# A change to a kernel

A Trainium2 kernel in raw Bass. Each change is traced through the code before it is run; then its result is given, and at the end why.

## The inputs

From the reference program:

~~~python
kernel_name = 'mk_prb_d1_jaxref_r4_eef77a'
_drawn_inputs = setup_inputs
def setup_inputs(seed: int=0):
    np.random.seed(seed)
    _w = jnp.asarray
    def _L0_attn_setup():
        import jax, jax.numpy as jnp
        import numpy as np
        B, T, D, H = (2, 512, 256, 16)
        DH = D // H
        ROPE_BASE = 10000.0
        def _rope(Xh, cos, sin):
            x0 = Xh[..., 0::2]
            x1 = Xh[..., 1::2]
            r0 = cos * x0 - sin * x1
            r1 = sin * x0 + cos * x1
            return jnp.stack((r0, r1), axis=-1).reshape(Xh.shape)
        key = jax.random.key(seed)
        ks = jax.random.split(key, 5)
        s = 1.0 / np.sqrt(D)
        return {'X': jax.random.normal(ks[0], (B, T, D), dtype=jnp.float32), 'W_q': jax.random.normal(ks[1], (D, D), dtype=jnp.float32) * s, 'W_k': jax.random.normal(ks[2], (D, D), dtype=jnp.float32) * s, 'W_v': jax.random.normal(ks[3], (D, D), dtype=jnp.float32) * s, 'W_o': jax.random.normal(ks[4], (D, D), dtype=jnp.float32) * s}
    _L0_attn_in = _L0_attn_setup()
    def _L0_ffn_setup():
        import jax, jax.numpy as jnp
        import numpy as np
        FP8_E4M3_MAX = 448.0
        def fake_quant_fp8(t):
            amax = jnp.max(jnp.abs(t))
            scale = FP8_E4M3_MAX / jnp.maximum(amax, 1e-12)
            q = (t * scale).astype(jnp.float8_e4m3fn).astype(jnp.float32)
            return q / scale
        key = jax.random.key(seed)
        k1, k2, k3 = jax.random.split(key, 3)
        d_in, d_out = (256, 256)
        x = jax.random.normal(k1, (4, 2048, d_in), dtype=jnp.float32)
        weight = jax.random.normal(k2, (d_out, d_in), dtype=jnp.float32) * (1.0 / np.sqrt(d_in))
        bias = jax.random.normal(k3, (d_out,), dtype=jnp.float32) * 0.01
        return {'x': x, 'weight': weight, 'bias': bias}
    _L0_ffn_in = _L0_ffn_setup()
    _d = {'L0_attn_X': _L0_attn_in['X'], 'L0_attn_W_q': _L0_attn_in['W_q'], 'L0_attn_W_k': _L0_attn_in['W_k'], 'L0_attn_W_v': _L0_attn_in['W_v'], 'L0_attn_W_o': _L0_attn_in['W_o'], 'L0_ffn_weight': _L0_ffn_in['weight'], 'L0_ffn_bias': _L0_ffn_in['bias']}
    _x0 = _d['L0_attn_X']
    _d['L0_attn_X'] = jax.random.normal(jax.random.fold_in(jax.random.key(seed), 1), (8, 512, 256), dtype=_x0.dtype)
    del _x0
    return _d
def setup_inputs(seed=0):
    import zlib
    import numpy as np
    out = dict(_drawn_inputs(seed))
    spreads = {}
    factors = {'L0_ffn_bias': 8.0}
    for name, (base, spread) in spreads.items():
        noise = np.random.default_rng([zlib.crc32(name.encode()), seed]).standard_normal(out[name].shape)
        drawn = base * np.exp(spread * noise) if base else spread * noise
        out[name] = jnp.asarray(drawn.astype(out[name].dtype))
    for name, factor in factors.items():
        out[name] = (out[name] * factor).astype(out[name].dtype)
    return out
~~~

## The kernel

This version passes the check below. Parts that the changes do not touch are left out, as marked.

~~~python
from contextlib import ExitStack
import numpy as np
import concourse.bass as bass
from concourse import mybir
F32 = mybir.dt.float32
BF16 = mybir.dt.bfloat16
F32R = mybir.dt.float32r
F16 = mybir.dt.float16
U32 = mybir.dt.uint32
ALU = mybir.AluOpType
ACT = mybir.ActivationFunctionType
AX = mybir.AxisListType
P = 128
NB, T, D = 8, 512, 256
H, DH = 16, 16
J = DH // 2
NQ = T // P
NC = D // P
HG = 4
NG = H // HG
SLOTS = 5 * NG
LEAD = 10
PAIR = 2 * T
SCALE = float(DH) ** -0.5
EPS = 1e-5
FP8_MAX = 448.0
NEG = -3.0e38
Q_PARTS = ((0,), (0, 1))
K_PARTS = ((0, 1), (0,))
HALF_STACK = 16 * (len(Q_PARTS) + len(K_PARTS))
ROWS = 3 * DH
HALF, HH = P // 2, H // 2
VW = DH + 1
SHIFT = 2
ONE_EXP, RANGE_EXP = 15, 4
MAX_BANKS = [[(0, 3, 0)], [(0, 0, 0), (0, 2, P)], [(1, 3, 0)], [(1, 0, 0), (1, 2, P)], [(0, 1, 0), (1, 1, 2 * P)]]
BANKS = H // 2 * len(MAX_BANKS)
ITEMS = H * NQ
ITEMS_UP_TO = [sum(len(MAX_BANKS[i % len(MAX_BANKS)]) for i in range(f + 1)) for f in range(BANKS)]
assert BANKS == 2 * SLOTS and ITEMS_UP_TO[-1] == ITEMS
OFFSETS = {("v", 0): -11, ("v", 1): -6, ("mt", 0): -4, ("mt", 1): 1, ("mt", 2): 6, ("mt", 3): 11,
           ("o", 0): 23, ("o", 1): 24, ("o", 2): 27, ("at", 0): 27, ("o", 3): 28, ("at", 1): 33,
           ("fin", 0): 39, ("fin", 1): 40, ("fin", 2): 42, ("fin", 3): 45,
           ("qk", 0): -30, ("qk", 1): -28, ("qk", 2): -25, ("qk", 3): -23}
LAST_FINS = {("fin", 0): 31, ("fin", 1): 32, ("fin", 2): 34, ("fin", 3): 35}
SPREAD = [(15, "spread", 0, 0), (17, "spread", 0, 1)]
EARLY = {("qk", 1, 0): -LEAD - 1, ("qk", 1, 1): -LEAD - 1, ("qk", 1, 2): -9, ("qk", 1, 3): -8, ("v", 0, 0): -2, ("v", 0, 1): -1}
CHAIN = {("rotate", 0): -27, ("high", 0): -24, ("low", 0): -23, ("write", 0): -21, ("rotate", 1): -21, ("high", 1): -19,
         ("low", 1): -18, ("write", 1): -16, ("read", 0, 0): -19, ("read", 0, 1): -15, ("read", 1, 0): -12,
         ("read", 1, 1): -7}
EARLY_CHAIN = {("rotate", 0): -10, ("high", 0): -9, ("low", 0): -8, ("write", 0): -7, ("rotate", 1): -7, ("high", 1): -6,
               ("low", 1): -5, ("write", 1): -4, ("read", 0, 0): -5, ("read", 0, 1): -1, ("read", 1, 0): 4,
               ("read", 1, 1): 5}
TURN_SLOT = {2: -10, 3: -8, 4: -7, 5: -6, 6: -4, 7: -3}
FILL = {slot: 6 for slot in range(-LEAD, 0)}
BUSY = {slot: 8 for slot in (0, 2, 4, 5, 7, 20, 22, 25)}
LARGEST_SLOT = (0, 2, 4, 5, 7, 8, 9, 11)
DVE_STATS, ACT_STATS = (0, 1, 2, 3, 6, 7), (4, 5)
def schedule():
    order = {key: i for i, key in enumerate(OFFSETS)}
    items = [(EARLY.get((kind, n, k), SLOTS * n + (LAST_FINS[kind, k] if (kind, n) == ("fin", NB - 2) else off)),
              order[kind, k], kind, n, k)
             for (kind, k), off in OFFSETS.items() for n in range(NB) if (kind, n) != ("qk", 0)]
    items += [(slot, len(order), kind, n, k) for slot, kind, n, k in SPREAD]
    items += [(slot, len(order), "busy", slot, count) for slot, count in BUSY.items()]
    return [(slot, kind, n, k) for slot, _, kind, n, k in sorted(items) if n < NB - 1 or kind not in ("o", "at", "fin")]
SHARED = schedule()
SHARED_BANK = {item[1:]: i % 2 for i, item in enumerate(SHARED)}
FIRST_SLOT, END_SLOT = -LEAD - 1, SLOTS * NB + 3
HALVES = 2 * SLOTS
ST_BANK = [i % 2 for i in range(HALVES)]
ST_BEFORE = [i - 2 for i in range(HALVES)]
def shared_at(slot, *kinds):
    return [item[1:] for item in SHARED if item[0] == slot and item[1] in kinds]
def exponent_slot(slot):
    n, s = divmod(slot, SLOTS)
    return (n, s) if 0 <= n < NB else None
def maximum_slot(slot):
    return exponent_slot(slot + LEAD)
def batch_at(slot, offset, first=0):
    n, rest = divmod(slot - offset, SLOTS)
    return n if rest == 0 and first <= n < NB else None
def chain_at(slot, *step):
    if slot == EARLY_CHAIN[step]:
        return 1
    return batch_at(slot, CHAIN[step], 2)
def residual_at(slot, loop, last, last_but_one=None):
    for n in range(NB):
        if slot == SLOTS * n + (last if n == NB - 1 else last_but_one or loop if n == NB - 2 else loop):
            return n
    return None
QUANT_STEPS = ("qv", "qe", "qc", "qw", "xq")
def quant_at(slot, step):
    k = QUANT_STEPS.index(step)
    first, last, loop = (25, 26, 27, 28, 30), (8, 9, 12, 13, 15), (11, 13, 14, 24, 26)
    return [n for n in range(NB) if SLOTS * n + (first if n == 0 else last if n == NB - 1 else loop)[k] == slot]
def wait_past(eng, sem, count):
    if not (isinstance(count, int) and count <= 0):
        eng.wait_ge(sem, count)
def unit_parts(u, half):
    if u < 2:
        return [(2 * u + half, 0, 0)]
    if u < 4:
        return [(2 * (u - 2) + half, 3, 0), (2 * (u - 2) + half, 1, P)]
    return [(2 * half + i, 2, 2 * P * i) for i in range(2)]
def attention_ffn_block(nc, x, wq, wk, wv, wo, wf, bias, cos, sin, out):
    with ExitStack() as ctx:
        def sb(name, shape, dt=F32):
            return ctx.enter_context(nc.sbuf_tensor(name, shape, dt))
        def pb(name, shape):
            return ctx.enter_context(nc.psum_tensor(name, shape, F32))
        def sem(name):
            return ctx.enter_context(nc.semaphore(name))
# ... lines 114 to 144 left out
        nmean = sb("nmean", [P, NB, NQ])
        half = sb("half", [P, NQ])
        rstd = sb("rstd", [P, NB, NQ])
        shift_x = sb("shift_x", [P, NB, NQ])
        sums = sb("sums", [P, len(ACT_STATS), NQ])
        squares = sb("squares", [P, len(ACT_STATS), NQ])
        unread = sb("unread", [P, NQ, D], BF16)
        amax = sb("amax", [P, NB + 1])
# ... lines 153 to 169 left out
        def xq_of(n):
            return xq[:, n % 2]
        def residual_of(n):
            return x_res[:, n % 2]
        def q_rows(n, h, rows, cols):
            lo = HALF * (h // HH)
            return q_st[lo:lo + rows, n % 2, h % HH, cols]
        def k_rows(n, h, rows, cols):
            lo = HALF * (h // HH)
            return k_st[lo:lo + rows, n % 2, h % HH, cols]
        def x_of(n):
            return xnT[:, n].rearrange("p c (u d) -> p (c u) d", d=D)
# ... lines 182 to 187 left out
        m_ps = [pb(f"m_ps{i}", [P, T]) for i in range(2)]
        shared = {item: m_ps[bank] for item, bank in SHARED_BANK.items()}
        first_ps = m_ps + s_ps[0:2]
        tail_o, tail_at = s_ps + m_ps[0:1], m_ps[1:2] + st_ps + [o_ps]
        turn_ps = (st_ps[0], o_ps)
        w_max_ps = st_ps[1]
        qk_dram = nc.dram_tensor("qk_parts", [2, 2, 2, 2, J, H, T], F16, kind="Internal").ap()
# ... lines 195 to 258 left out
        def halves(n):
            return [(0, 1), (1, 2)] if n == 0 else [(0, 2)]
        def rotate(eng, n, w):
            eng.wait_ge(roped, 4 * n + 2 * w + 2)
            wait_past(eng, low_done[w], 2 * n)
            eng.tensor_tensor(rot[:, w, 0], prod[:, w, 0], prod[:, w, 2], ALU.subtract).then_inc(rotated[w], 1)
            eng.tensor_tensor(rot[:, w, 1], prod[:, w, 1], prod[:, w, 3], ALU.add).then_inc(rotated[w], 1)
        def low(eng, n, w):
            for a, z in halves(n):
                eng.wait_ge(rotated[w], 2 * n + z)
                eng.wait_ge(hi_done[w], 2 * n + z)
                eng.tensor_tensor(parts[:, w, 1, a:z, :], rot[:, w, a:z], parts[:, w, 0, a:z, :],
                                  ALU.subtract).then_inc(low_done[w], z - a)
        block = ctx.enter_context(nc.Block())
        @block.sync
        def _(eng):
            def load_x(n):
                eng.dma_start(x_of(n), x[n].rearrange("(n p) d -> p n d", p=P)).then_inc(x_in[n], 16)
            def write_parts(n, w):
                eng.wait_ge(low_done[w], 2 * n + 2)
                eng.dma_start(qk_dram[n % 2, w].rearrange("t r j h n -> (j h) (t r) n"),
                              parts[:, w].rearrange("p t r n -> p (t r) n")).then_inc(parts_out[w], 16)
            def write_first(w):
                for t, (done, out_) in enumerate(((hi_done, early_out), (low_done, parts_out))):
                    eng.wait_ge(done[w], 2)
                    eng.dma_start(qk_dram[0, w].rearrange("t r j h n -> (j h) t r n")[:, t],
                                  parts[:, w, t]).then_inc(out_[w], 16)
            def read_stack(n, w, i, heads_of=None, done=None):
# ... lines 287 to 295 left out
                for run_ in runs:
                    rows = DH * len(run_)
                    eng.dma_start(dst[row:row + rows, n % 2, at, :],
                                  src[DH * run_[0]:DH * run_[0] + rows, heads_of, :]).then_inc(done, 16)
                    row += rows
            def shift_rows(n, g):
                c = NG * n + g
                eng.wait_ge(shift_done, c + 1)
                row, at = HALF * (g * HG // HH) + ROWS, g * HG % HH
                for t in range(SHIFT):
                    eng.dma_start(q_st[row + t:row + t + 1, n % 2, at:at + HG, :],
                                  shift[:, t, :]).then_inc(shift_in[c % 2], 16)
            def load_residual(n):
                wait_past(eng, y_out, 16 * (n - 1))
                eng.dma_start(residual_of(n), x[n].rearrange("(n p) d -> p n d", p=P)).then_inc(res_in, 16)
            def store(n):
                to = out[n].rearrange("(n p) d -> p n d", p=P)
                if n < NB - 1:
                    eng.wait_ge(fin_done, 4 * n + 4)
                    eng.dma_start(to, residual_of(n)).then_inc(y_out, 16)
                else:
                    for qb in range(NQ):
                        eng.wait_ge(fin_done, 4 * n + qb + 1)
                        eng.dma_start(to[:, qb, :], residual_of(n)[:, qb, :]).then_inc(y_out, 16)
# ... lines 320 to 337 left out
            for slot in range(FIRST_SLOT, END_SLOT):
                n = residual_at(slot, 20, 14)
                if n is not None:
                    load_residual(n)
                for g, off in enumerate((-3, 2, 7, 12)):
                    n = batch_at(slot, off)
                    if n is not None:
                        shift_rows(n, g)
                for w in range(2):
                    n = chain_at(slot, "write", w)
                    if n is not None:
                        write_parts(n, w)
                for i, w in ((0, 0), (0, 1), (1, 0), (1, 1)):
                    n = chain_at(slot, "read", i, w)
                    if n is not None:
                        read_stack(n, w, i)
                for n in range(NB - 1):
# ... lines 355 to 359 left out
        def _(eng):
            eng.memset(ident[:, :], 0.0).then_inc(consts, 1)
            eng.memset(half[:, :], -0.5).then_inc(consts, 1)
            eng.memset(causal[:, :], 0.0).then_inc(consts, 1)
            eng.memset(ones2[:, :], 1.0).then_inc(consts, 1)
# ... lines 365 to 369 left out
            def mean_of_sum(i):
                eng.wait_ge(ln_sum, NQ * (i + 1))
                eng.tensor_scalar(nmean[:, ACT_STATS[i], :], sums[:, i, :], -1.0 / D, None, ALU.mult).then_inc(ln_mean, 1)
            def invert(n):
                if n in ACT_STATS:
                    i = ACT_STATS.index(n)
                    eng.wait_ge(ln_square, NQ * (i + 1))
                    eng.tensor_scalar(ve[:, n, :], squares[:, i, :], 1.0 / D, EPS, ALU.mult, ALU.add).then_inc(ln_var, 1)
                    eng.wait_ge(ln_var, i + 1)
                else:
                    eng.wait_ge(ln_ve, 2 * (DVE_STATS.index(n) + 1))
                eng.tensor_tensor(rstd[:, n, :], ve[:, n, :], half[:, :], ALU.pow).then_inc(ln_rstd, 1)
                eng.wait_ge(ln_rstd, 2 * n + 1)
                eng.tensor_tensor(shift_x[:, n, :], nmean[:, n, :], rstd[:, n, :], ALU.mult).then_inc(ln_rstd, 1)
            def fill_ones(par):
                eng.memset(k_st[:, par, :, :].rearrange("p h t -> p (h t)").bitcast(F32),
                           float(np.array([2.0 ** ONE_EXP] * 2, np.float16).view(np.float32)[0])).then_inc(consts, 1)
            def split_weights(w):
                parts_of, raw = ((w_parts[0], wq_sb), (w_parts[1], wk_sb))[w]
                eng.wait_ge(w_high, w + 1)
                eng.tensor_tensor(parts_of[:, 1], raw, parts_of[:, 0].bitcast(F32), ALU.subtract).then_inc(w_split, 1)
            def split_x(n):
                eng.wait_ge(x_high, n)
                wait_past(eng, full["qk"], 4 * n if n > 1 else 0)
                eng.tensor_tensor(x_parts[:, 1], xnT[:, n], x_parts[:, 0].bitcast(F32), ALU.subtract)\
                   .then_inc(x_split, 1)
# ... lines 396 to 423 left out
            eng.wait_ge(consts, 9)
            for i in range(len(ACT_STATS)):
                mean_of_sum(i)
            eng.wait_ge(low_done[1], 2)
# ... lines 428 to 430 left out
            for slot in range(FIRST_SLOT, END_SLOT):
                at = exponent_slot(slot)
                n = batch_at(slot, -32, 2)
                if n is not None:
                    split_x(n)
                if at is not None:
                    mask(*at)
                if slot == -LEAD - 1:
# ... lines 439 to 444 left out
                for name, step, w in (("rotate", rotate, 0), ("low", low, 0), ("rotate", rotate, 1), ("low", low, 1)):
                    n = chain_at(slot, name, w)
                    if n is not None:
                        step(eng, n, w)
                if slot == 22:
# ... lines 450 to 462 left out
                n = residual_at(slot, 31, 17, 28)
                if n is not None:
                    eng.wait_ge(res_in, 16 * (n + 1))
                    eng.tensor_tensor(residual_of(n), residual_of(n),
# ... lines 467 to 469 left out
        def _(eng):
# ... lines 471 to 484 left out
            def largest(n):
                eng.wait_ge(xnT_copied, 2 * (n + 1))
                eng.tensor_reduce(amax[:, n:n + 1], x_of(n), AX.XY, ALU.max,
                                  apply_absolute_value=True).then_inc(amax_done, 1)
            def rope(n, k, bank):
                r, w = k % 2, k // 2
                eng.wait_ge(full["qk"], 4 * n + k + 1)
                if r == 0:
                    wait_past(eng, rotated[w], 2 * n)
                a, c = (prod[:, w, 0], prod[:, w, 1]) if r == 0 else (prod[:, w, 3], prod[:, w, 2])
                to_range = qk_scale[:, w:w + 1]
                eng.scalar_tensor_tensor(out=a, in0=bank[:, :], scalar=to_range, in1=cos_sb[:, :], op0=ALU.mult, op1=ALU.mult)
                eng.scalar_tensor_tensor(out=c, in0=bank[:, :], scalar=to_range, in1=sin_sb[:, :], op0=ALU.mult, op1=ALU.mult)\
                   .then_inc(roped, 1)
            def weight_step(s):
# ... lines 500 to 508 left out
                if s == 15:
                    eng.wait_ge(full["spread"], 1)
                    eng.tensor_reduce(amax_r[:, :], shared["spread", 0, 0][0:2, 0:P], AX.X, ALU.max).then_inc(wquant, 1)
                    eng.wait_ge(consts, 6)
                    eng.wait_ge(wquant, 1)
                    eng.tensor_tensor(amax_d[:, :], ident[0:2, 0:2], amax_r[:, 0:1].to_broadcast([2, 2]), ALU.mult)\
                       .then_inc(wquant, 1)
                if s == 17:
                    eng.wait_ge(full["spread"], 2)
                    eng.tensor_scalar(amax_b[:, :], shared["spread", 0, 1][:, 0:2], 1e-12, None, ALU.max)\
                       .then_inc(wquant, 1)
                    eng.wait_ge(wquant, 3)
                    eng.reciprocal(inv[:, :], amax_b[:, :]).then_inc(wquant, 1)
                    eng.tensor_scalar(unscale[:, :], shared["spread", 0, 1][:, 0:2], 1e-12, 1.0 / FP8_MAX, ALU.max, ALU.mult)\
                       .then_inc(wquant, 1)
                    eng.wait_ge(wquant, 5)
# ... lines 525 to 532 left out
                    eng.tensor_scalar(qe[:, 0:nw], qe[:, 0:nw], 2.0 ** -6, 1.5 * 2.0 ** 20, ALU.max, ALU.mult)\
                       .then_inc(wquant, 1)
            def row_max(n, f):
                pair, m = divmod(f, len(MAX_BANKS))
                at = BANKS * n + f
                eng.wait_ge(s_full, at + 1)
                if f % (BANKS // NG) == 0 and n > 0:
                    eng.wait_ge(full["mt"], NG * (n - 1) + f // (BANKS // NG) + 1)
                eng.sem_inc(max_begun)
                for h, qb, col in MAX_BANKS[m]:
                    e = (2 * pair + h) * NQ + qb
                    w = P * (qb + 1)
                    eng.tensor_tensor_reduce(scratch[:, at % 3, col:col + w], s_ps[at % 3][:, col:col + w],
                                             causal[:, T - w:T], 1.0, NEG, ALU.add, ALU.max,
                                             rowmax[:, e:e + 1]).then_inc(max_done, 1)
            def norm(n, qb, bank):
                o = bank[:, :].rearrange("p (h w) -> p h w", h=H)
                eng.wait_ge(full["o"], 4 * n + qb + 1)
                wait_past(eng, normed, 4 * n + qb)
                eng.reciprocal(rden[:, :, None], o[:, :, DH:DH + 1]).then_inc(recip_done, 1)
                eng.wait_ge(recip_done, 4 * n + qb + 1)
                if qb == 0:
                    wait_past(eng, full["at"], 2 * n)
                eng.tensor_tensor(attn[:, qb, :].rearrange("p (h w) -> p h w", h=H), o[:, :, 0:DH],
                                  rden[:, :, None].to_broadcast([P, H, DH]), ALU.mult).then_inc(normed, 1)
            def finish(n, qb, bank):
                eng.wait_ge(full["fin"], 4 * n + qb + 1)
                if qb == 0:
                    eng.wait_ge(res_done, n + 1)
                eng.scalar_tensor_tensor(out=residual_of(n)[:, qb, :], in0=bank[:, 0:D], scalar=both[:, 0:1],
                                         in1=residual_of(n)[:, qb, :], op0=ALU.mult, op1=ALU.add)\
                   .then_inc(fin_done, 1)
            def split_max(n, g, bank):
                c = NG * n + g
                rows = ITEMS // NG
                eng.wait_ge(full["mt"], c + 1)
                if c > 0:
                    eng.wait_ge(shift_in[(c - 1) % 2], 32 * ((c - 1) // 2 + 1))
                eng.tensor_scalar(shift[:, 0, :], bank[0:rows, 0:P], -2.0 ** -ONE_EXP, None, ALU.mult).then_inc(shift_hi, 1)
                eng.wait_ge(shift_hi, c + 1)
                eng.scalar_tensor_tensor(out=shift[:, 1, :], in0=bank[0:rows, 0:P], scalar=-2.0 ** -ONE_EXP,
                                         in1=shift[:, 0, :], op0=ALU.mult, op1=ALU.subtract)\
                   .then_inc(shift_done, 1)
            def weights_largest():
                eng.wait_ge(w_qk_in, 16 * 2)
                eng.tensor_reduce(w_max[:, :], prob[2][:, :].rearrange("p (w e) -> p w e", w=2), AX.X, ALU.max,
                                  apply_absolute_value=True).then_inc(w_max_done, 1)
                eng.wait_ge(consts, 6)
                eng.wait_ge(w_max_full, 1)
                eng.tensor_reduce(w_max_r[:, :], w_max_ps[0:2, 0:P], AX.X, ALU.max).then_inc(w_max_done, 1)
                eng.wait_ge(w_max_done, 2)
                eng.tensor_scalar(w_max_d[:, :], ident[0:2, 0:2], w_max_r[:, 0:1], None, ALU.mult).then_inc(w_max_done, 1)
            def weights_range():
                eng.wait_ge(w_max_full, 2)
                eng.tensor_scalar(w_exp[:, :].bitcast(U32), w_max_ps[:, 0:2].bitcast(U32), 0x7F800000, None,
                                  ALU.bitwise_and).then_inc(w_max_done, 1)
                eng.wait_ge(w_max_done, 4)
                eng.tensor_scalar(w_exp[:, :], w_exp[:, :], 2.0 ** -60, None, ALU.max).then_inc(w_max_done, 1)
                eng.wait_ge(w_max_done, 5)
                eng.reciprocal(w_inv[:, :], w_exp[:, :]).then_inc(w_max_done, 1)
                eng.tensor_scalar(exp_scale[:, :], w_exp[:, 0:1], w_exp[:, 1:2], SCALE * 4.0 ** -RANGE_EXP, ALU.mult,
                                  ALU.mult).then_inc(w_max_done, 1)
                eng.wait_ge(w_max_done, 6)
                eng.tensor_scalar(qk_scale[:, :], w_inv[:, :], 2.0 ** RANGE_EXP, None, ALU.mult).then_inc(w_max_done, 1)
                eng.wait_ge(w_max_done, 8)
            statistics(0)
            weights_largest()
            statistics(1)
            weights_range()
            eng.wait_ge(cos_in, 16 * 2)
            rope(0, 0, first_ps[0])
            rope(0, 1, first_ps[1])
            rotate(eng, 0, 0)
            rope(0, 2, first_ps[2])
            low(eng, 0, 0)
            rope(0, 3, first_ps[3])
            rotate(eng, 0, 1)
            low(eng, 0, 1)
            statistics(2, 3)
            for slot in range(FIRST_SLOT, END_SLOT):
                at = maximum_slot(slot)
                if at is not None:
                    n, s = at
                    row_max(n, 2 * s)
                    row_max(n, 2 * s + 1)
                if slot in LARGEST_SLOT:
                    largest(LARGEST_SLOT.index(slot))
                weight_step(slot)
                if slot in (-LEAD, -LEAD + 3):
                    statistics(6 if slot == -LEAD else 7)
                for kind, n, k in shared_at(slot, "qk", "o", "fin", "mt"):
                    {"qk": rope, "o": norm, "fin": finish, "mt": split_max}[kind](n, k, shared[kind, n, k])
                for n in quant_at(slot, "qe"):
                    eng.wait_ge(qv_done, n + 1)
                    eng.tensor_scalar(qe[:, :].bitcast(U32), qv[:, :].bitcast(U32), 0x7F800000, None,
                                      ALU.bitwise_and).then_inc(qe_done, 1)
                for n in quant_at(slot, "qc"):
                    eng.wait_ge(qe_done, n + 1)
                    eng.tensor_scalar(qe[:, :], qe[:, :], 2.0 ** -6, 1.5 * 2.0 ** 20, ALU.max, ALU.mult)\
                       .then_inc(qc_done, 1)
            for qb in range(NQ):
                norm(NB - 1, qb, tail_o[qb])
            for qb in range(NQ):
                finish(NB - 1, qb, tail_o[qb])
        @block.scalar
        def _(eng):
            def normalise(n):
                eng.wait_ge(ln_rstd, 2 * n + 2)
                for t in range(NQ):
                    eng.activation(x_of(n)[:, t, :], x_of(n)[:, t, :], ACT.Identity, bias=shift_x[:, n, t:t + 1],
                                   scale=rstd[:, n, t:t + 1]).then_inc(xn_done, 1)
            def add_up(i):
                eng.wait_ge(x_in[ACT_STATS[i]], 16)
                wait_past(eng, ln_sum, NQ * i)
                for t in range(NQ):
                    eng.activation(unread[:, t, :], x_of(ACT_STATS[i])[:, t, :], ACT.Identity, accum_out=sums[:, i, t:t + 1])\
                       .then_inc(ln_sum, 1)
            def add_squares(i):
                eng.wait_ge(ln_mean, i + 1)
                eng.wait_ge(ln_sum, NQ * len(ACT_STATS))
                wait_past(eng, ln_square, NQ * i)
                for t in range(NQ):
                    eng.activation(unread[:, t, :], x_of(ACT_STATS[i])[:, t, :], ACT.Square,
                                   bias=nmean[:, ACT_STATS[i], t:t + 1], accum_out=squares[:, i, t:t + 1])\
                       .then_inc(ln_square, 1)
            def copy_turned(n):
                eng.wait_ge(xn_turned, 2 * n + 2)
                for c in range(NC):
                    eng.copy(xnT[:, n, c, :], turn_ps[c][:, :]).then_inc(xnT_copied, 1)
            def high(n, w):
                wait_past(eng, parts_out[w], 16 * n)
                for a, z in halves(n):
                    eng.wait_ge(rotated[w], 2 * n + z)
                    eng.copy(parts[:, w, 0, a:z, :], rot[:, w, a:z]).then_inc(hi_done[w], z - a)
            def high_x(n):
                eng.wait_ge(xnT_copied, 2 * n + 2)
                wait_past(eng, full["qk"], 4 * n if n > 1 else 0)
                eng.copy(x_parts[:, 0], xnT[:, n]).then_inc(x_high, 1)
            def exp(n, s):
                g, u = divmod(s, 5)
                if n > 0 or g > 0:
                    eng.wait_ge(pv_done, 8 * n + 2 * (g - 1) + (1, 1, 2, 2, 2)[u])
                for half in range(2):
                    eng.wait_ge(st_full, 2 * (SLOTS * n + s) + half + 1)
                    eng.activation(prob[u][:, half * T:(half + 1) * T], st_ps[ST_BANK[2 * s + half]][:, :],
                                   ACT.Exp, scale=exp_scale[:, 0:1]).then_inc(exp_done, 1)
            def copy_v(n, i, bank):
                eng.wait_ge(full["v"], 2 * n + i + 1)
                if i == 0:
                    wait_past(eng, pv_done, 8 * (n - 1))
                eng.copy(v_sb[:, n % 2, 2 * i:2 * i + 2, :, 0:DH],
                         bank[:, :].rearrange("p (k h w) -> p k h w", k=2, h=H)).then_inc(v_copied, 1)
            def copy_heads(n, g):
                eng.wait_ge(pv_done, 8 * n + 2 * (g + 1))
                if g == 0:
                    wait_past(eng, full["o"], 4 * n)
                eng.copy(heads[:, g, :], o_ps[:, :]).then_inc(heads_copied, 1)
            def copy_at(n, i, bank):
                eng.wait_ge(full["at"], 2 * n + i + 1)
                wait_past(eng, full["fin"], 4 * (n - 1) + 2 * i + 2)
                eng.copy(attnT[:, 2 * i:2 * i + 2], bank[:, :].rearrange("p (q c n) -> p q c n", q=2, c=NC))\
                   .then_inc(at_copied, 1)
            def copy_last_at(qb, bank):
                n = NB - 1
                eng.wait_ge(full["at"], 2 * n + qb + 1)
                eng.wait_ge(full["fin"], 4 * n)
                eng.copy(attnT[:, qb], bank[:, 0:D].rearrange("p (c n) -> p c n", c=NC)).then_inc(at_copied, 1)
            nw = NC * D
            normalise(0)
            eng.wait_ge(w_qk_in, 16 * 2)
            for parts_of, raw in zip(w_parts, (wq_sb, wk_sb)):
                eng.copy(parts_of[:, 0], raw).then_inc(w_high, 1)
            copy_turned(0)
            normalise(1)
            add_up(0)
            high(0, 0)
            copy_turned(1)
            add_up(1)
            high(0, 1)
            high_x(1)
            add_squares(0)
            add_squares(1)
            normalise(2)
            normalise(3)
            for slot in range(FIRST_SLOT, END_SLOT):
                if slot == -1:
                    eng.wait_ge(w_split, 2)
                    eng.wait_ge(consts, 9)
                    eng.wait_ge(w_max_done, 8)
                n = batch_at(slot, -34, 2)
                if n is not None:
                    high_x(n)
                n = batch_at(slot, 22)
                if n is not None:
                    copy_heads(n, NG - 1)
                at = exponent_slot(slot)
                if at is not None:
                    exp(*at)
                for n in [n for n, at_slot in TURN_SLOT.items() if at_slot == slot]:
                    copy_turned(n)
                    if n + 2 < NB:
                        normalise(n + 2)
                for n, i in [(n, i) for _, n, i in shared_at(slot - 1, "v")]:
                    copy_v(n, i, shared["v", n, i])
                if slot == 19:
                    eng.wait_ge(wquant, 7)
                    eng.mul(qv[:, 0:nw], wf_sb[:, :, :].rearrange("p c n -> p (c n)"), scale[:, 1:2])\
                       .then_inc(wf_scaled, 1)
                if slot == 20:
                    eng.mul(wo_sb[:, :, :], wo_sb[:, :, :], scale[:, 0:1]).then_inc(wo_scaled, 1)
                    eng.wait_ge(wo_scaled, 1)
                    eng.mul(wo_sb[:, :, :], wo_sb[:, :, :], scale[:, 1:2]).then_inc(wo_scaled, 1)
                for n in quant_at(slot, "qv"):
                    if n == 0:
                        eng.wait_ge(wquant, 10)
                    wait_past(eng, xq_done, n)
                    eng.mul(qv[:, :].rearrange("p (c t) -> p c t", c=NC), xnT[:, n], scale[:, 0:1])\
                       .then_inc(qv_done, 1)
                for n, i in [(n, i) for _, n, i in shared_at(slot, "at")]:
                    copy_at(n, i, shared["at", n, i])
                for g in range(NG - 1):
                    n = batch_at(slot, 5 * g + 7)
                    if n is not None:
                        copy_heads(n, g)
                for w in range(2):
                    n = chain_at(slot, "high", w)
                    if n is not None:
                        high(n, w)
            for qb in range(NQ):
                copy_last_at(qb, tail_at[qb])
        @block.tensor
        def _(eng):
            eng.wait_ge(consts, 6)
            def keep_busy(count, bank=s_ps[2]):
                for _ in range(count):
                    eng.matmul(bank[:, 0:P], ident[:, :], ident[:, :], start=True, stop=True)
            def turn_rows(n):
                eng.wait_ge(xn_done, NQ * (n + 1))
                for c in range(NC):
                    wait_past(eng, xnT_copied, 2 * (n - 1) + c + 1)
                    for t in range(NQ):
                        mm = eng.transpose(turn_ps[c][:, t * P:(t + 1) * P], x_of(n)[:, t, c * P:(c + 1) * P],
                                           ident[:, :])
                    mm.then_inc(xn_turned, 1)
            def project_whole(k):
                if k == 0:
                    eng.wait_ge(w_qk_in, 16 * 2)
                    eng.wait_ge(xnT_copied, 2)
                w = (wq_sb, wk_sb)[k // 2]
                for c in range(NC):
                    mm = eng.matmul(first_ps[k][:, :], w[:, c, k % 2, :], xnT[:, 0, c, :],
                                    start=(c == 0), stop=(c == NC - 1))
                mm.then_inc(full["qk"], 1)
            def project(n, k, bank):
                eng.wait_ge(x_split, n)
                eng.wait_ge(w_split, 2)
                terms = [(wp, xp, c) for wp, xp in ((0, 0), (0, 1), (1, 0)) for c in range(NC)]
                for i, (wp, xp, c) in enumerate(terms):
                    mm = eng.matmul(bank[:, :], w_parts[k // 2][:, wp, c, k % 2, :], x_parts[:, xp, c, :],
                                    start=(i == 0), stop=(i == len(terms) - 1))
                return mm
            def attend(n, s, half, at):
                g, u = divmod(s, 5)
                i, units = 2 * s + half, unit_parts(u, half)
                if at == 0:
                    if u == 0 and half == 0:
                        c = NG * n + g
                        eng.wait_ge(shift_in[c % 2], 32 * (c // 2 + 1))
                    wait_past(eng, exp_done, HALVES * n + ST_BEFORE[i] + 1)
                j, kb, col = units[at]
                h = g * HG + j
                mm = eng.matmul(st_ps[ST_BANK[i]][:, col:col + T - kb * P],
                                k_rows(n, h, ROWS + SHIFT, slice(kb * P, (kb + 1) * P)),
                                q_rows(n, h, ROWS + SHIFT, slice(kb * P, T)), start=True, stop=True)
                if at == len(units) - 1:
                    mm.then_inc(st_full, 1)
            def compare(n, f, at):
                pair, m = divmod(f, len(MAX_BANKS))
                if at == 0:
                    if n == 0 and f in (0, BANKS // NG):
                        eng.wait_ge(first_in[f // (BANKS // NG)], HALF_STACK)
                    elif f % (BANKS // 2) == 0:
                        i = f // (BANKS // 2)
                        eng.wait_ge(stack_in[i], HALF_STACK * (n + i))
                    wait_past(eng, max_done, ITEMS * n + (ITEMS_UP_TO[f - 3] if f >= 3 else ITEMS_UP_TO[f - 3] - ITEMS))
                i, qb, col = MAX_BANKS[m][at]
                h = 2 * pair + i
                mm = eng.matmul(s_ps[(BANKS * n + f) % 3][:, col:col + (qb + 1) * P],
                                q_rows(n, h, ROWS, slice(qb * P, (qb + 1) * P)),
                                k_rows(n, h, ROWS, slice(0, (qb + 1) * P)), start=True, stop=True)
                if at == len(MAX_BANKS[m]) - 1:
                    mm.then_inc(s_full, 1)
            def scores(at, ahead):
                for half in range(2):
                    for i in range(2):
                        if at is not None and i < len(unit_parts(at[1] % 5, half)):
                            attend(*at, half, i)
                        if ahead is not None and i < len(MAX_BANKS[(2 * ahead[1] + half) % len(MAX_BANKS)]):
                            compare(ahead[0], 2 * ahead[1] + half, i)
            def project_v(n, i, bank):
                eng.wait_ge(xnT_copied, 2 * n + 2)
                if n == 0:
                    eng.wait_ge(w_in, 16 * 4)
                for t in range(2):
                    for c in range(NC):
                        mm = eng.matmul(bank[:, t * D:(t + 1) * D], xnT[:, n, c, (2 * i + t) * P:(2 * i + t + 1) * P],
                                        wv_sb[:, c, :], start=(c == 0), stop=(c == NC - 1))
                return mm
            def turn_heads(n, qb, bank):
                eng.wait_ge(heads_copied, 4 * n + 4)
                for g in range(NG):
                    mm = eng.transpose(bank[:, g * P:(g + 1) * P], heads[:, g, qb * P:(qb + 1) * P],
                                       ident[:, :])
                return mm
            def turn_attn(n, qb, bank, at):
                eng.wait_ge(normed, 4 * n + qb + 1)
                for c in range(NC):
                    mm = eng.transpose(bank[:, at + c * P:at + (c + 1) * P], attn[:, qb, c * P:(c + 1) * P],
                                       ident[:, :])
                return mm
            def turn_two(n, i, bank):
                turn_attn(n, 2 * i, bank, 0)
                return turn_attn(n, 2 * i + 1, bank, D)
            def output_of_attn(n, qb, bank, first):
                eng.wait_ge(at_copied, 2 * n + (qb // 2 if n < NB - 1 else qb) + 1)
                if (n, qb) == (0, 0):
                    eng.wait_ge(wo_scaled, 2)
                for c in range(NC):
                    mm = eng.matmul(bank[:, 0:D], attnT[:, qb, c, :], wo_sb[:, c, :],
                                    start=(first and c == 0), stop=(not first and c == NC - 1))
                return mm
            def output_of_input(n, qb, bank, first):
                if qb == 0:
                    eng.wait_ge(xq_done, n + 1)
                for c in range(NC):
                    mm = eng.matmul(bank[:, 0:D], xq_of(n)[:, c, qb * P:(qb + 1) * P], wf_q[:, c, :],
                                    start=(first and c == 0), stop=(not first and c == NC - 1))
                return mm
            def outputs(n, qb, bank):
                output_of_attn(n, qb, bank, True)
                return output_of_input(n, qb, bank, False)
            def turn_max(n, g, bank):
                per = ITEMS // NG
                eng.wait_ge(max_done, ITEMS * n + per * (g + 1))
                return eng.transpose(bank[0:per, 0:P], rowmax[:, per * g:per * (g + 1)], ident[:, :])
            def spread_maxima(n, step, bank):
                if step == 0:
                    eng.wait_ge(amax_done, NB + 3)
                    return eng.transpose(bank[0:2, 0:P], amax2[:, :], ident[:, :])
                eng.wait_ge(wquant, 2)
                return eng.matmul(bank[:, 0:2], ones2[:, :], amax_d[:, :], start=True, stop=True)
            def pv(n, g, masks, blocks):
                for kb, us in blocks:
                    if kb == 0:
                        wait_past(eng, heads_copied, 4 * n + g)
                    if g == 0 and kb < 2:
                        eng.wait_ge(v_copied, 2 * n + kb + 1)
                    eng.wait_ge(masked, SLOTS * n + 5 * g + masks)
                    for u in us:
                        for i, k, col in [(i, k, T * half + col) for half in range(2)
                                          for i, k, col in unit_parts(u, half)]:
                            if k == kb:
                                mm = eng.matmul(o_ps[32 * i:32 * i + VW, kb * P:T],
                                                v_sb[:, n % 2, kb, g * HG + i, :],
                                                prob[u][:, col:col + T - kb * P],
                                                start=(kb == 0), stop=(kb == 2),
                                                skip_group_check=True)
                return mm
            def first_block(n, g):
                pv(n, g, 2, ((0, (0, 1)),)).then_inc(pv_done, 1)
            def other_blocks(n, g):
                pv(n, g, 5, ((1, (2, 3)), (3, (2, 3)), (2, (4,)))).then_inc(pv_done, 1)
            def bank_free(item):
                kind, n, k = item
                at = [i[1:] for i in SHARED].index(item)
                if at >= 2:
                    kind, n, k = SHARED[at - 2][1:]
                    if kind == "spread":
                        eng.wait_ge(wquant, 1 + 2 * k)
                    elif kind != "busy":
                        done, per = reader[kind]
                        eng.wait_ge(done, per * n + k + 1)
                else:
                    eng.wait_ge(roped, at + 1)
            do = {"qk": project, "v": project_v, "o": turn_heads, "at": turn_two, "fin": outputs,
                  "mt": turn_max, "spread": spread_maxima}
            keep_busy(22)
            eng.wait_ge(w_max_done, 1)
            eng.transpose(w_max_ps[0:2, 0:P], w_max[:, :], ident[:, :]).then_inc(w_max_full, 1)
            turn_rows(0)
            eng.wait_ge(w_max_done, 3)
            eng.matmul(w_max_ps[:, 0:2], ones2[:, :], w_max_d[:, :], start=True, stop=True).then_inc(w_max_full, 1)
            keep_busy(4)
            for k in range(4):
                project_whole(k)
            turn_rows(1)
            keep_busy(20)
            eng.wait_ge(low_done[1], 2)
            keep_busy(24)
            eng.wait_ge(w_max_done, 4)
            for slot in range(FIRST_SLOT, END_SLOT):
                if slot == 0:
                    eng.wait_ge(xnT_copied, 2 * NB)
                    eng.wait_ge(consts, 9)
                scores(exponent_slot(slot), maximum_slot(slot))
                for n in [n for n, at_slot in TURN_SLOT.items() if at_slot == slot]:
                    turn_rows(n)
                if slot in FILL:
                    keep_busy(FILL[slot], st_ps[1])
                for item in shared_at(slot, "busy", *do):
                    bank_free(item)
                    if item[0] == "busy":
                        keep_busy(item[2], shared[item])
                        continue
                    do[item[0]](item[1], item[2], shared[item]).then_inc(full[item[0]], 1)
                if slot == SLOTS * NB:
                    pv(NB - 1, NG - 1, 4, ((1, (2, 3)), (3, (2, 3))))
                n = batch_at(slot, 21)
                if n == NB - 1:
                    pv(n, NG - 1, 5, ((2, (4,)),)).then_inc(pv_done, 1)
                elif n is not None:
                    other_blocks(n, NG - 1)
                for g in range(NG):
                    n = batch_at(slot, 5 * g + 3)
                    if n is not None:
                        first_block(n, g)
                    n = batch_at(slot, 5 * g + 6)
                    if n is not None and g < NG - 1:
                        other_blocks(n, g)
            last = NB - 1
            eng.wait_ge(max_done, ITEMS * NB)
            eng.wait_ge(fin_done, 4 * last)
            for qb in range(NQ):
                turn_heads(last, qb, tail_o[qb]).then_inc(full["o"], 1)
            eng.wait_ge(exp_done, HALVES * NB)
            for qb in range(NQ):
                turn_attn(last, qb, tail_at[qb], 0).then_inc(full["at"], 1)
                if qb > 0:
                    output_of_attn(last, qb - 1, tail_o[qb - 1], False).then_inc(full["fin"], 1)
                output_of_input(last, qb, tail_o[qb], True)
            output_of_attn(last, NQ - 1, tail_o[NQ - 1], False).then_inc(full["fin"], 1)
def kernel(L0_attn_X, L0_attn_W_q, L0_attn_W_k, L0_attn_W_v, L0_attn_W_o, L0_ffn_weight, L0_ffn_bias):
    import concourse.bacc as bacc
    from concourse.bass_utils import run_bass_kernel_spmd
    def turned(w):
        return np.ascontiguousarray(np.asarray(w).T)
    def pairs(w):
        return np.ascontiguousarray(np.asarray(w).reshape(H, J, 2, D).transpose(3, 2, 1, 0).reshape(D, 2, J * H))
    theta = (np.float32(10000.0) ** (np.float32(-2.0) * np.arange(J, dtype=np.float32) / np.float32(DH)))
    angles = (np.arange(T, dtype=np.float32)[:, None] * theta.astype(np.float32)[None, :]).T
    cos = np.ascontiguousarray(np.repeat(np.cos(angles), H, axis=0).astype(np.float32))
    sin = np.ascontiguousarray(np.repeat(np.sin(angles), H, axis=0).astype(np.float32))
    arrays = {"x": np.ascontiguousarray(np.asarray(L0_attn_X)), "wq": pairs(L0_attn_W_q), "wk": pairs(L0_attn_W_k),
              "wv": turned(L0_attn_W_v), "wo": turned(L0_attn_W_o), "wf": turned(L0_ffn_weight),
              "bias": np.ascontiguousarray(np.asarray(L0_ffn_bias)), "cos": cos, "sin": sin}
    nc = bacc.Bacc("TRN2", target_bir_lowering=False, num_devices=1)
    args = [nc.dram_tensor(f"{k}_dram", a.shape, F32, kind="ExternalInput").ap() for k, a in arrays.items()]
    args.append(nc.dram_tensor("out_dram", (NB, T, D), F32, kind="ExternalOutput").ap())
    attention_ffn_block(nc, *args)
    r = run_bass_kernel_spmd(nc, [{f"{k}_dram": a for k, a in arrays.items()}], core_ids=[0])
    return r.results[0]["out_dram"]
~~~

## The check

Each version is built for the chip and then run in the instruction-level simulator with its race detector on. The run must end, and the outputs must be finite and agree with the reference within bounds. A version can fail by a data race, a semaphore race, a deadlock, NaN or inf, wrong values, a read of memory that it has not written, or a refusal by the build. The simulator fills memory that was never written with NaN and refuses most reads of bytes that still belong to an earlier tile.

## Change 1, to the kernel above

~~~diff
--- before.py
+++ after.py
@@ -822,13 +822,12 @@
                                 k_rows(n, h, ROWS, slice(0, (qb + 1) * P)), start=True, stop=True)
                 if at == len(MAX_BANKS[m]) - 1:
                     mm.then_inc(s_full, 1)
-            def scores(at, ahead):
-                for half in range(2):
-                    for i in range(2):
-                        if at is not None and i < len(unit_parts(at[1] % 5, half)):
-                            attend(*at, half, i)
-                        if ahead is not None and i < len(MAX_BANKS[(2 * ahead[1] + half) % len(MAX_BANKS)]):
-                            compare(ahead[0], 2 * ahead[1] + half, i)
+            def scores(at, ahead, half):
+                for i in range(2):
+                    if at is not None and i < len(unit_parts(at[1] % 5, half)):
+                        attend(*at, half, i)
+                    if ahead is not None and i < len(MAX_BANKS[(2 * ahead[1] + half) % len(MAX_BANKS)]):
+                        compare(ahead[0], 2 * ahead[1] + half, i)
             def project_v(n, i, bank):
                 eng.wait_ge(xnT_copied, 2 * n + 2)
                 if n == 0:
@@ -934,7 +933,7 @@
                 if slot == 0:
                     eng.wait_ge(xnT_copied, 2 * NB)
                     eng.wait_ge(consts, 9)
-                scores(exponent_slot(slot), maximum_slot(slot))
+                scores(exponent_slot(slot), maximum_slot(slot), 0)
                 for n in [n for n, at_slot in TURN_SLOT.items() if at_slot == slot]:
                     turn_rows(n)
                 if slot in FILL:
@@ -959,6 +958,7 @@
                     n = batch_at(slot, 5 * g + 6)
                     if n is not None and g < NG - 1:
                         other_blocks(n, g)
+                scores(exponent_slot(slot), maximum_slot(slot), 1)
             last = NB - 1
             eng.wait_ge(max_done, ITEMS * NB)
             eng.wait_ge(fin_done, 4 * last)
~~~

### Trace

1. Hunks.
- `scores` gains a `half` argument. Each call issues only that half's `attend` and `compare` (banks `st_ps[half]` and `s_ps[(40n+f)%3]`; semaphores `st_full`, `s_full`).
- The call at the slot head passes 0.
- A new call with 1 ends the slot body, after `turn_rows`, `keep_busy`, the shared items and the `pv` blocks. Counts, shapes and operands are unchanged.

2. Coverage. Every slot from -11 to 162 makes both calls. `compare` runs for slots -10..149, `attend` for 0..159. Order within each kind is still i=2s then 2s+1, so the n-th `st_full` or `s_full` increment belongs to the same bank as before. `exp` waits `2*(SLOTS*n+s)+half+1` and `row_max` waits `at+1`, which match. Nothing is dropped; in the last exponent slot, 159, half 1 still precedes `pv` at slot 160.

3. Could the later half 1 overwrite a bank in use? `attend` half 1 of slot s waits `exp_done` >= 2s, which covers the previous reader of `st_ps[1]`. `compare` with f=2s+1 waits `max_done` through f-3. `keep_busy(FILL[slot], st_ps[1])` runs only in slots -10..-1, before the first `attend`. Turned rows use `st_ps[0]` and `o_ps` in slots -10..-3, also before it. For slots >= 0 the middle work writes `m_ps` and `o_ps` only. Banks are disjoint, and each group opened with `start=True` keeps its own bank. The waits travel with the functions.

4. The real question is a cycle. The Trainium skill's PSUM page states that VectorE and ScalarE queues are strict FIFO and that matmuls complete in program order. In slot s the vector queue does `row_max(2s)`, `row_max(2s+1)`, then rope, norm, finish and split_max. `row_max(2s+1)` now needs matmuls behind the tensor queue's shared items. So no shared item of slot s may wait on a vector read of slot s. Likewise `exp` of slot s needs half 1, so nothing in the middle may need scalar work placed after `exp`, or gpsimd work after `mask`, in slot s.

5. `bank_free` waits for the reader of the item two places back; three items in one slot would close a cycle. Offsets modulo 20: fin1 0, mt1 1, fin2 2, o0 3, o1 4, fin3 5, mt2 6, o2 and at0 7, o3 8, v0 9, qk0 10, mt3 11, qk1 12, at1 13, v1 14, qk2 15, mt0 16, qk3 17, fin0 19. At most two share a slot. Extras: slot 15 has qk(2,2) with spread 0; slot 17 has qk(2,3) with spread 1; slot 151 has mt(7,3) with fin(6,0); slot -11 has qk(1,0) and qk(1,1), which wait `roped` 1 and 2 from the prologue. BUSY slots 0, 2, 4, 5, 7, 20, 22, 25 hold no other item, since `fin` first comes at 39 and `o` at 23. Every two-back reader is in an earlier slot.

6. Data waits of the items. at0 at 20n+27 needs `normed` 4n+2, from o1 at +24. at1 at +33 needs o3 at +28. fin0 at +39, or +31 for batch 6, needs at0's copy at +27; fin2 of batch 6 at +34 needs the copy at +33, one slot back. mt(0,0) at -4 needs 16 maxima, done by slot -6. Spread 1 at 17 needs `wquant` 2, from slot 15. Spread 0 needs `amax_done` 11; its weight maxima sit in partly omitted `weight_step` lines. Printed dependencies never reach half 1 of their own slot.

7. `pv`. `first_block` at 5g+3 needs masks of slots 5g and 5g+1; `other_blocks` at 5g+6 needs slots through 5g+4. At 160, four masks mean slots 155..158; at 161, slot 159. `heads_copied` for g comes from the scalar queue at 5g+2. All are earlier slots. In reverse, `exp` at 5g+2 needs `other_blocks(g-1)` from 5g+1.

8. Is there a forward wait across slots? `copy_heads(n,0)` in scalar slot 20n+7 needs `full["o"]` 4n, and o3 of batch n-1 is issued at tensor slot 20n+8. There, half 0 waits `exp_done` of the previous slot and `max_done` of vector slot 20n+6, and o3's two-back item is o2, normalised in vector slot 20n+7. So o3 issues, `copy_heads` goes on, and `first_block(n,1)` in the same slot gets its `heads_copied` 4n+1. Half 1 is not on that path.

9. Lead-in. `turn_rows(2)` at -10 needs `normalise(2)`, issued before the loop. `turn_rows(3)` at -8 needs `copy_turned(2)` from scalar slot -10. `turn_rows(4)` at -7 needs `xnT_copied` 7, from scalar slot -8. `turn_rows(6)` at -4 needs `normalise(6)`, scalar slot -7, and vector `statistics(6)` after the maxima of slot -10. `turn_rows(7)` at -3 needs `normalise(7)` in scalar slot -6 and `statistics(7)` after the maxima of -7. Each looks at least one slot back.

10. One longer path needs care. `statistics(7)` now needs half 1 of slot -7, behind `turn_rows(4)`, which needs scalar slot -8. Scalar slot -9 runs `high(1,0)`, waiting for gpsimd `rotate(1,0)` of slot -10. If gpsimd called `invert(7)` before that rotate, a cycle would close: invert(7), statistics(7), turn_rows(4), copy_turned(3), high, rotate. The places of the late `invert` calls are in omitted gpsimd lines. Its consumer `normalise(7)` comes only at scalar slot -6; an `invert(7)` at gpsimd slot -9 or later does not close this cycle. This stays open but is not shown.

11. Do other engines take a tensor increment as proof that half 1 of the same slot is done? Readers of `st_ps` and `s_ps` use their own counts. `shift_rows(n,g)` rewrites `q_st` rows of batch n-2 after mt(n,g) at 20n-4 or later, while that batch's last attend is at 20n-21. Stack reads begin at 20n-19; the body of `read_stack` is partly omitted, but two whole slots lie between. `rowmax` reuse waits `full["mt"]`, itself gated by `max_done`.

12. Tail. After the loop, `max_done` 512, `fin_done` 28 and `exp_done` 320 are waited as before; all half 1 work precedes them on the queue.

13. Weighing. The printed lines give no race and no cycle. The riskiest new position is half 1 behind the shared items, closed by `SHARED[at - 2]` always lying in an earlier slot; the riskiest banks are closed by the `exp_done` and `max_done` waits. The remaining danger is a hang through the unseen `invert(7)` placement. The forecast is a pass.

Verdict before the run: it passes the check (chance of passing: 84 in 100).

### Result

The version deadlocked.

~~~text
DeadlockException: Deadlock detected!
simulate(): machine quiescent with 7 timeline(s) still parked — deadlock:
  Core 0: ACT waits for PE, PE waits for ACT.
  Core 0: ACT is stuck at I-3172 (Activation, kernel.py:677): st_full (Sem146) is 31 and must be >= 32. PE I-4762 (Matmult, kernel.py:804) would add 1, but comes 2 instructions after I-4759, where PE is stuck; 288 more instructions would add to it.
  Core 0: PE is stuck at I-4759 (EventSemaphore, just before kernel.py:880): v_copied (Sem159) is 3 and must be >= 4. ACT I-3174 (TensorCopy, kernel.py:683) would add 1, but comes 1 instruction after I-3172, where ACT is stuck; 12 more instructions would add to it.
  Core 0: PL is stuck at I-507 (EventSemaphore, just before kernel.py:407): exp_done (Sem156) is 31 and must be >= 32. ACT I-3172 (Activation, kernel.py:677) would add 1, but ACT is stuck at it; 288 more instructions would add to it.
  Core 0: DVE is stuck at I-1475 (EventSemaphore, just before kernel.py:545): s_full (Sem147) is 51 and must be >= 52. PE I-4765 (Matmult, kernel.py:820) would add 1, but comes 4 instructions after I-4759, where PE is stuck; 268 more instructions would add to it.
  Core 0: SP is stuck at I-129 (DMACopy, kernel.py:306): shift_done (Sem166) is 4 and must be >= 5. DVE I-1498 (TensorScalarPtr, kernel.py:573) would add 1, but comes 21 instructions after I-1475, where DVE is stuck; 27 more instructions would add to it.
~~~

## Trying a fix

Five parked engines are listed, though seven timelines are counted. ACT is in `exp(0, 15)`: `2 * 15 + 1 + 1` gives `st_full` 32, half 1 of slot 15. PE's `v_copied` 4 comes from `bank_free`: slot 14 holds ("v", 1, 1), slot 15 holds ("qk", 2, 2), then ("spread", 0, 0). The spread item is two places after the v item, so it waits `2 * 1 + 1 + 1`. But `copy_v` goes by `shared_at(slot - 1, "v")`: ACT issues it in slot 15, after `exp`. The new last call put half 1 behind that item, closing the cycle. A repair must issue half 1 before the spread item. Doing so also frees DVE for its own slot-15 work, which moving `copy_v` would not. No other v item has two items in the next slot.

~~~diff
--- before.py
+++ after.py
@@ -940,4 +940,6 @@
                     keep_busy(FILL[slot], st_ps[1])
                 for item in shared_at(slot, "busy", *do):
+                    if item[0] == "spread":
+                        scores(exponent_slot(slot), maximum_slot(slot), 1)
                     bank_free(item)
                     if item[0] == "busy":
@@ -959,5 +961,6 @@
                     if n is not None and g < NG - 1:
                         other_blocks(n, g)
-                scores(exponent_slot(slot), maximum_slot(slot), 1)
+                if not shared_at(slot, "spread"):
+                    scores(exponent_slot(slot), maximum_slot(slot), 1)
             last = NB - 1
             eng.wait_ge(max_done, ITEMS * NB)
~~~

Slots 15 and 17 hold one spread item each, so half 1 is still issued once per slot and in the same order. In slot 15 it precedes the `v_copied` wait; `exp`, then `copy_v`, can finish. `qk` ahead of it looks back to slots 12 and 14 at most. The lead-in ran, so the `invert(7)` doubt is gone. What remains is a later cycle through left-out lines; recounted shared items and `pv` waits show none. Chance of passing: 90 in 100.

The patched version passed the check.

The run confirms that half 1 ahead of spread 0 removes the cycle; the patched version was not run on a chip. It gives up the later place of half 1 behind the spread items in slots 15 and 17. Slot 17 did not need this: spread 1 looks back to mt(1,0), read in slot 16. "which moving `copy_v` would not" is not so on the printed lines: once PE passed spread 0, half 1 would release `row_max`. Only a left-out source of `amax_done` could alter that, so it was a guess. Nor does "A repair must issue half 1 before the spread item" follow: with `copy_v` ahead of `exp` in slot 15, the printed cycle would be open as well. "slots 12 and 14 at most" is loose: `bank_free` for qk(2,2) waits on qk(2,1), slot 12.

## Why change 1 failed

A matmul may stand behind a bank wait only if the read that ends this wait does not itself stand, on its own queue, behind a consumer of that matmul. A chip would hang too: the skill's PSUM page gives ScalarE a strict FIFO queue and completes matmuls in program order, and its hang page lists unsatisfiable semaphore waits as a cause (not run). Before change 1, half 1 stood ahead of the shared items.

The trace in hindsight. Step 5 went wrong. It found qk(2,2) and spread 0 together in slot 15, then concluded "Every two-back reader is in an earlier slot". What it had established is that the item `SHARED[at - 2]` is in an earlier slot; the slot of its reader was assumed to match. For "v" items the reader comes one slot after the item.

Step 4 had already stated the right test: nothing in the middle may need scalar work placed after `exp` in the same slot. It was never applied to `copy_v`. Step 6 checked spread 0 for `amax_done` but not for its bank, so its closing claim, "Printed dependencies never reach half 1 of their own slot", fails once the bank wait is counted. Step 13 rested its "no cycle" on step 5's claim. Step 11 also miscounts, without bearing on this fault: between the last attend at 20n-21 and the stack reads at 20n-19 lies one whole slot, not two.

Step 10's worry about `invert(7)` did not materialise: all engines got past the lead-in, and the patched version passed.

To carry over. When matmuls that another in-order engine waits for are moved behind bank-reuse waits, find for each such wait the slot and queue position of the reader that increments the semaphore, not the slot of the item that filled the bank. Check slots holding two items separately, since there the item two places back may be only one slot old.
